# A change to a kernel

A Trainium2 kernel in raw Bass. Each change is traced through the code before it is run; then its result is given, and at the end why.

## The inputs

From the reference program:

~~~python
kernel_name = 'mk_adaln_d1_jaxref_r8_ff96c9'
~~~

The reference program's inputs, by name, type and shape:

~~~text
L0_attn_x: float32 [16, 256, 128]
L0_attn_w_q: float32 [128, 128]
L0_attn_w_k: float32 [128, 128]
L0_attn_w_v: float32 [128, 128]
L0_attn_w_o: float32 [128, 128]
L0_ffn_k0: bool [256, 512]
L0_ffn_k1: bool [512, 512]
L0_ffn_k2: bool [512, 128]
L0_ffn_s0: float32 []
L0_ffn_s1: float32 []
L0_ffn_s2: float32 []
L0_c: float32 [16, 128]
L0_wmod: float32 [128, 768]
~~~

## The kernel

This version passes the check below. Parts that the changes do not touch are left out, as marked.

~~~python
import concourse.bass as bass
from concourse import mybir
from contextlib import ExitStack
import numpy as np
BATCHES, SEQ, EMB, HEADS = 16, 256, 128, 16
HEAD_DIM = EMB // HEADS
HIDDEN = 512
LANES = 128
TILES = SEQ // LANES
PARTS = 3
PRODUCTS = [(0, 0), (0, 1), (0, 2), (1, 0), (1, 1), (2, 0)]
SHARED = (4, 5)
# ... lines 13 to 17 left out
QUADS = HEADS // QUAD
# ... lines 19 to 21 left out
QUAD_AT = TILES * QUAD * BLOCK
# ... lines 23 to 25 left out
GROUP = 4
GROUPS = BATCHES * TILES // GROUP
BLOCKS = HIDDEN // LANES
STEPS = HEADS // 2
LEAD = 4
# ... lines 31 to 39 stand in the diff
        self.slot, self.pair = k % RING, k % 2
        self.known = k if isinstance(turn, int) else None
    def plus(self, d):
        return Batch(self.turn, self.k + d)
    def exists(self):
        return self.known is None or 0 <= self.known < BATCHES
    def number(self):
        return self.turn * RING + self.k
    def count(self, each, extra):
        return self.turn * (RING * each) + (self.k * each + extra)
    def in_slot(self, each):
        return self.turn * each + (self.k // RING + 1) * each
    def early(self):
        return self.known is not None and self.known < PROLOGUE
def wait(engine, sem, value):
    if not isinstance(value, int) or value > 0:
        engine.wait_ge(sem, value)
def adaln_block(nc: bass.Bass, x, wq, wk, wv, wo, rope, eye, pick, c_t, wmod, k0, k1, k2, scales, gate_rows, out):
# ... lines 58 to 62 left out
    with ctx:
        def sb(name, shape, dt=f32):
            return ctx.enter_context(nc.sbuf_tensor(name, shape, dt))
        def ps(name, shape):
            return ctx.enter_context(nc.psum_tensor(name, shape, f32))
        def sem(name):
            return ctx.enter_context(nc.semaphore(name))
        X = sb("X", [LANES, BATCHES, TILES, EMB])
# ... lines 71 to 80 left out
        MOD = sb("MOD", [EMB, 6, BATCHES])
        PICK = sb("PICK", [LANES, 2, LANES])
        GATE = sb("GATE", [EMB, 4, 2, BATCHES])
        SCALE = sb("SCALE", [LANES, 3])
        SIGN = sb("SIGN", [LANES, 2])
        SIGN2 = sb("SIGN2", [LANES, 2, 2])
        SIZE = sb("SIZE", [LANES, 5])
# ... lines 88 to 103 left out
        VS = [sb(f"VS{r}", [LANES, QUADS * V_STEP]) for r in range(RING)]
# ... lines 105 to 118 left out
        U0 = sb("U0", [EMB, 2, HIDDEN], u8)
        U1 = sb("U1", [LANES, BLOCKS, HIDDEN], u8)
        U2 = sb("U2", [LANES, BLOCKS, EMB], u8)
        W0 = sb("W0", [EMB, HIDDEN], f32r)
        W1 = sb("W1", [LANES, BLOCKS, HIDDEN], f32r)
        W2 = sb("W2", [LANES, BLOCKS, EMB], f32r)
        FBN = sb("FBN", [LANES, GROUP, 6])
        FMV = sb("FMV", [LANES, GROUP, 2])
        FLN = sb("FLN", [LANES, 4, GROUP])
        FXH = sb("FXH", [LANES, GROUP, EMB])
        FH = sb("FH", [EMB, 2, SEQ])
        WDIFF = sb("WDIFF", [EMB, HIDDEN])
        FHHI = sb("FHHI", [EMB, 2 * SEQ], f32r)
        FHLO = sb("FHLO", [EMB, 2 * SEQ], f32r)
        HI = [sb(f"HI{n}", [LANES, BLOCKS, GROUP * LANES], f32r) for n in range(2)]
        LO = [sb(f"LO{n}", [LANES, BLOCKS, GROUP * LANES], f32r) for n in range(2)]
        FY = sb("FY", [EMB, 2, SEQ])
        OUT = sb("OUT", [LANES, GROUP, EMB])
        S1 = [ps(f"S1{n}", [LANES, 2, TILES, SEQ]) for n in range(2)]
        S2 = [ps(f"S2{n}", [LANES, TILES, SEQ]) for n in range(2)]
        OT = ps("OT", [LANES, 2, SEQ])
        P = ps("P", [LANES, 2 * SEQ])
        MT_PSUM = P[:, 0:SEQ // 2].bitcast(bf16)
        S1_BANKS = [S1[n][:, a, :, :].rearrange("p t k -> p (t k)") for n in range(2) for a in range(2)]
        S2_BANKS = [S2[n][:, :, :].rearrange("p t k -> p (t k)") for n in range(2)]
# ... lines 144 to 146 left out
        x_loaded = [sem(f"x_loaded{n}") for n in range(5)]
        eye_loaded, wqk_loaded, wv_loaded, wo_loaded = sem("eye_loaded"), sem("wqk_loaded"), sem("wv_loaded"), sem("wo_loaded")
        pick_loaded = sem("pick_loaded")
        gates_loaded, rope_loaded = sem("gates_loaded"), sem("rope_loaded")
        mod_loaded = sem("mod_loaded")
        ffn_loaded = sem("ffn_loaded")
        npart_set = sem("npart_set")
        ones_set, eyeb_set, one_set = sem("ones_set"), sem("eyeb_set"), sem("one_set")
        row_ones_set = [sem(f"row_ones_set{n}") for n in range(RING)]
        c_exp, silu_step, mod_ready, mod_step = sem("c_exp"), sem("silu_step"), sem("mod_ready"), sem("mod_step")
        mod_copied = sem("mod_copied")
        bn_ready, stats_ready, rstd_ready, var_ready, ln_step = sem("bn_ready"), sem("stats_ready"), sem("rstd_ready"), sem("var_ready"), sem("ln_step")
        xhat_ready, xT_ready, hT_ready = sem("xhat_ready"), sem("xT_ready"), sem("hT_ready")
        swapped = sem("swapped")
        q_ready, k_ready, v_ready, v_copied = sem("q_ready"), sem("k_ready"), sem("v_ready"), sem("v_copied")
        turned_q, turned_k, sum_ready = sem("turned_q"), sem("turned_k"), sem("sum_ready")
        part1, rest_ready, part2, part3 = sem("part1"), sem("rest_ready"), sem("part2"), sem("part3")
        stack_ready = [sem(f"stack_ready{n}") for n in range(RING)]
        mrows_ready = [sem(f"mrows_ready{n}") for n in range(RING)]
        norow_set = sem("norow_set")
        s1_ready, max_ready, mpart_step, mparts_ready = sem("s1_ready"), sem("max_ready"), sem("mpart_step"), sem("mparts_ready")
        mT_ready, mT_copied = sem("mT_ready"), sem("mT_copied")
        s2_ready, exp_ready, pv_ready, ot_copied = sem("s2_ready"), sem("exp_ready"), sem("pv_ready"), sem("ot_copied")
        y_turned, rden_ready, y_normed = sem("y_turned"), sem("rden_ready"), sem("y_normed")
        yT_ready, yT_copied, o_ready, x1_ready = sem("yT_ready"), sem("yT_copied"), sem("o_ready"), sem("x1_ready")
# ... lines 172 to 177 stand in the diff
        block_ready, hi_ready, lo_ready = sem("block_ready"), sem("hi_ready"), sem("lo_ready")
        y_ready, y_gated, y_back, out_ready, out_stored = (sem("y_ready"), sem("y_gated"), sem("y_back"),
                                                           sem("out_ready"), sem("out_stored"))
        STACK_DMAS = len(PRODUCTS)
        def stacked(b):
            first = 16 * STACK_DMAS
            return b.in_slot(first + 16) - 16
        X_CHUNKS = [0, 1, 2, 4, 8, 16]
        def projection_bank(b, which):
            return START[which] if b.early() else P
        def value_columns(r, first, last):
            blocks = VS[r][:, :].rearrange("p (q n) -> p q n", q=QUADS)[:, :, 0:QUAD_AT]
            return blocks.rearrange("p q (n x) -> p q n x", x=BLOCK)[:, :, :, first:last]
        def value_block(r, quad, t, c):
# ... lines 192 to 198 stand in the diff
            if layer == 0 and not (isinstance(g, int) and g == 0):
                f = (4, 0, 1, 2)[f]
            return FBANKS[f]
        block = ctx.enter_context(nc.Block())
        @block.sync
        def _(sp):
            def load_x(n):
                sp.dma_start(X[:, X_CHUNKS[n]:X_CHUNKS[n + 1]], x_v[:, X_CHUNKS[n]:X_CHUNKS[n + 1]]).then_inc(x_loaded[n], 16)
# ... lines 207 to 215 left out
            sp.dma_start(WMOD[:, 2 * EMB:6 * EMB], wmod[:, 2 * EMB:6 * EMB]).then_inc(gates_loaded, 16)
            sp.dma_start(SCALE[:, :], scales.to_broadcast([LANES, 3])).then_inc(gates_loaded, 16)
# ... lines 218 to 222 left out
            sp.dma_start(U0[:, :, :], k0.rearrange("(s p) n -> p s n", s=2)).then_inc(ffn_loaded, 16)
            sp.dma_start(U1[:, :, :], k1.rearrange("(s p) n -> p s n", s=BLOCKS)).then_inc(ffn_loaded, 16)
            sp.dma_start(U2[:, :, :], k2.rearrange("(s p) n -> p s n", s=BLOCKS)).then_inc(ffn_loaded, 16)
# ... lines 226 to 252 left out
            def iteration(b):
                prep, following = b.plus(3), b.plus(1)
                if prep.exists():
                    if b.known is None or prep.known >= RING:
                        clear_max_rows(prep)
                    swap(prep)
                if b.known == 0:
                    load_gates()
                if following.exists():
                    max_rows(following)
                if prep.exists():
                    whole_stack(prep)
# ... lines 265 to 279 left out
        def _(pool):
# ... lines 281 to 294 left out
            def normalise(b):
# ... lines 296 to 299 left out
                xs = X[:, b.known, :, :] if b.known is not None else X[:, bass.ds(b.number(), 1), :, :].rearrange("p o t e -> p (o t) e")
# ... lines 301 to 312 left out
            def rotate_and_split(b):
# ... lines 314 to 323 left out
                pool.tensor_tensor(REST[:, :, :], QK[:, :, :], QKP[b.pair][:, :, 0, :], ALU.subtract).then_inc(rest_ready, 1)
                wait(pool, rest_ready, b.count(1, 1))
                wait(pool, part2, b.count(1, 1))
                pool.tensor_tensor(QKP[b.pair][:, :, 2, :], REST[:, :, :], QKP[b.pair][:, :, 1, :],
                                   ALU.subtract).then_inc(part3, 1)
# ... lines 329 to 334 left out
            def second_part(b):
                pool.tensor_tensor(QKP[b.pair][:, :, 1, :], QK[:, :, :], QKP[b.pair][:, :, 0, :],
                                   ALU.subtract).then_inc(part2, 1)
            def split_max(b):
                wait(pool, max_ready, b.count(STEPS, STEPS))
# ... lines 340 to 344 left out
                pool.tensor_tensor(part[:, :, :, 0, :], nm, NZERO[:, :, :, :], ALU.add).then_inc(mpart_step, 1)
                wait(pool, mpart_step, b.count(3, 1))
                pool.tensor_tensor(NREST[:, :, :, :], nm, part[:, :, :, 0, :], ALU.subtract).then_inc(mpart_step, 1)
                wait(pool, mpart_step, b.count(3, 2))
                pool.tensor_tensor(part[:, :, :, 1, :], NREST[:, :, :, :], NZERO[:, :, :, :], ALU.add).then_inc(mpart_step, 1)
                wait(pool, mpart_step, b.count(3, 3))
                pool.tensor_tensor(part[:, :, :, 2, :], NREST[:, :, :, :], part[:, :, :, 1, :],
                                   ALU.subtract).then_inc(mparts_ready, 1)
            def gate_weights(b):
                wait(pool, o_ready, b.count(1, 0))
                ga = GA[:, b.known, :] if b.known is not None else GA[:, bass.ds(b.number(), 1), :].rearrange("p o e -> p (o e)")
                pool.tensor_tensor(WOG[:, :], WO[:, :], ga, ALU.mult).then_inc(wog_ready, 1)
            def iteration(b):
                tail, following, prep, ahead = b.plus(-1), b.plus(1), b.plus(3), b.plus(4)
                if tail.exists():
# ... lines 360 to 369 stand in the diff
                pool.wait_ge(f_stats, g + 1)
                if not isinstance(g, int) or g > 0:
                    pool.wait_ge(f_xhat, g)
                pool.tensor_tensor(FLN[:, 0, :], FMV[:, :, 1], CONST[:, 1, :], ALU.add).then_inc(f_ln_step, 1)
                pool.wait_ge(f_ln_step, g * 3 + 1)
                pool.tensor_tensor(FLN[:, 1, :], FLN[:, 0, :], CONST[:, 0, :], ALU.pow).then_inc(f_ln_step, 1)
                pool.wait_ge(f_ln_step, g * 3 + 2)
                pool.tensor_tensor(FLN[:, 2, :], FMV[:, :, 0], FLN[:, 1, :], ALU.mult).then_inc(f_ln_step, 1)
                pool.wait_ge(f_ln_step, g * 3 + 3)
                pool.tensor_tensor(FLN[:, 3, :], FLN[:, 2, :], CONST[:, 2, :], ALU.mult).then_inc(f_ln, 1)
            def h_low(g):
# ... lines 381 to 386 stand in the diff
            deviation(Batch(0, 0))
            pool.memset(NPART[:, :, :], 0.0).then_inc(npart_set, 1)
            pool.memset(NZERO[:, :, :, :], 0.0).then_inc(npart_set, 1)
# ... lines 390 to 403 left out
            iteration(Batch(0, 0))
            pool.wait_ge(wo_loaded, 16)
            pool.wait_ge(ga_loaded, 16)
# ... lines 407 to 425 stand in the diff
        @block.scalar
        def _(act):
            act.wait_ge(mod_loaded, 32)
# ... lines 429 to 432 left out
            def modulate(b):
                wait(act, xT_ready, b.count(1, 1))
                if b.known == 0:
                    act.wait_ge(mod_step, 2)
                act.activation(HT[:, :], P[:, 0:SEQ], ACT.Identity, bias=col(MOD, 0, b),
                               scale=col(MOD, 1, b)).then_inc(hT_ready, 1)
# ... lines 439 to 442 left out
            def copy_gates():
                act.wait_ge(gates_turned, 1)
                act.activation(GROWS[:, :], P[0:BATCHES, 0:EMB], ACT.Copy).then_inc(grows_copied, 1)
                act.wait_ge(grows_copied, 1)
                act.dma_start(gate_rows, GROWS[:, :]).then_inc(grows_stored, 16)
            def copy_v(b):
# ... lines 449 to 458 left out
            def copy_ot(b):
# ... lines 460 to 462 left out
            def copy_yt(b):
                wait(act, yT_ready, b.count(1, 1))
                wait(act, o_ready, b.count(1, 0))
                act.activation(YT[:, :], P[:, 0:SEQ], ACT.Copy).then_inc(yT_copied, 1)
            def copy_mt(b):
# ... lines 468 to 472 left out
            def iteration(b):
                tail, following, prep, ahead = b.plus(-1), b.plus(1), b.plus(3), b.plus(4)
                for s in range(STEPS):
                    exps(b, 2 * s)
                    exps(b, 2 * s + 1)
                    if tail.exists():
                        if s == ACT_AT["copy_ot"]:
                            copy_ot(tail)
                        if s == ACT_AT["copy_yt"]:
                            copy_yt(tail)
                    elif s == ACT_AT["copy_yt"]:
                        copy_gates()
                    if prep.exists() and s == ACT_AT["copy_v"]:
                        copy_v(prep)
                    if following.exists() and s == ACT_AT["copy_mt"]:
# ... lines 488 to 495 stand in the diff
                    act.wait_ge(f_hlo, g)
                for u in range(2):
                    n = g * 2 + u
                    c = slice(n, n + 1) if isinstance(g, int) else bass.ds(n, 1)
                    ins = act.activation(FH[:, u, :], turned_bank(g)[:, u * SEQ:(u + 1) * SEQ], ACT.Identity,
                                         bias=MOD[:, 3, c], scale=MOD[:, 4, c])
                ins.then_inc(f_hT, 1)
            def f_relu(g, layer, kb):
                act.wait_ge(block_ready, g * 8 + (4 * layer + kb + 1))
                act.activation(HI[layer][:, kb, :], layer_bank(g, layer, kb), ACT.Relu).then_inc(hi_ready, 1)
# ... lines 506 to 551 left out
            copy_mt(Batch(0, 0))
            iteration(Batch(0, 0))
            with act.Fori(0, 2) as turn:
                for j in range(RING):
                    iteration(Batch(turn, 1 + j))
            for b in range(9, BATCHES):
# ... lines 558 to 570 stand in the diff
                f_group(g, True)
            f_group(GROUPS - 1, False)
        @block.vector
        def _(dve):
            def at(b):
                return b.known if b.known is not None else bass.ds(b.number(), 1)
            def statistics(b):
# ... lines 578 to 580 left out
                for t in range(TILES):
                    dve.bn_stats(BN[:, t, :], X[:, at(b), t, :]).then_inc(bn_ready, 1)
# ... lines 583 to 597 left out
            def modulation_first():
                dve.wait_ge(mod_ready, 1)
                dve.tensor_copy(MOD[:, 0, :], MOD_PSUM[:, 0:BATCHES]).then_inc(mod_step, 1)
                dve.tensor_scalar(MOD[:, 1, :], MOD_PSUM[:, BATCHES:2 * BATCHES], 1.0, None, ALU.add).then_inc(mod_step, 1)
            def gates():
                dve.wait_ge(mod_copied, 1)
                dve.tensor_scalar(GATE[:, 0], MOD[:, 2:6:3, :], -1.0, None, ALU.mult)
                dve.tensor_scalar(GATE[:, 1], MOD[:, 2:6:3, :], 0.0, 2.0, ALU.is_ge, ALU.mult).then_inc(mod_step, 1)
                dve.wait_ge(mod_step, 3)
                dve.tensor_tensor(GATE[:, 2], MOD[:, 2:6:3, :], GATE[:, 0], ALU.max).then_inc(mod_step, 1)
                dve.wait_ge(mod_step, 4)
                dve.tensor_scalar(GATE[:, 3], GATE[:, 2], 0.25, None, ALU.max)
# ... lines 610 to 631 stand in the diff
                wait(dve, sum_ready, b.count(1, 0))
                dve.tensor_tensor(TURNED[:, 0, :], projection_bank(b, "q"), ROPE[:, 0, :], ALU.mult).then_inc(turned_q, 1)
            def turn_k(b):
                wait(dve, k_ready, b.count(1, 1))
                dve.tensor_tensor(TURNED[:, 1, :], projection_bank(b, "k"), ROPE[:, 1, :], ALU.mult).then_inc(turned_k, 1)
            def turn_qk(b):
# ... lines 638 to 641 left out
                dve.tensor_tensor(TURNED[:, :, :].rearrange("p a (r t) -> p a r t", r=2), qk,
                                  ROPE[:, :, :].rearrange("p a (r t) -> p a r t", r=2), ALU.mult).then_inc(turned_k, 1)
            def maxima(b, j):
# ... lines 645 to 647 left out
                dve.tensor_reduce(NMAX[:, b.pair, :, :, j].rearrange("p t a -> p a t"), S1[j % 2][:, :, :, :], AX.X, ALU.max,
                                  negate=True).then_inc(max_ready, 1)
            def normalise_y(b):
# ... lines 651 to 655 left out
                dve.tensor_tensor(YN[:, :, :].rearrange("p t (h d) -> p (t h) d", d=HEAD_DIM), y[:, :, 0:HEAD_DIM],
                                  RDEN[:, :, :].rearrange("p t h -> p (t h)").unsqueeze(2).to_broadcast(
                                      [LANES, TILES * HEADS, HEAD_DIM]), ALU.mult).then_inc(y_normed, 1)
            def add_attention(b):
                wait(dve, o_ready, b.count(1, 1))
                xs = X[:, at(b), :, :] if b.known is not None else X[:, at(b), :, :].rearrange("p o t e -> p (o t) e")
                dve.tensor_tensor(xs, P[:, 0:SEQ].rearrange("p (t e) -> p t e", t=TILES), xs,
                                  ALU.add).then_inc(x1_ready, 1)
            def iteration(b):
                tail, prep, ahead = b.plus(-1), b.plus(3), b.plus(5)
                for s in range(STEPS):
                    m = b.plus(1 + (s + LEAD) // STEPS)
                    if ahead.exists() and s == DVE_AT["statistics"] + 1:
                        ready_to_aggregate(ahead)
                    if m.exists():
                        maxima(m, (s + LEAD) % STEPS)
                    if prep.exists() and s == DVE_AT["turn"]:
                        turn_qk(prep)
                    if ahead.exists() and s == DVE_AT["statistics"]:
                        statistics(ahead)
                    if tail.exists():
                        if s == DVE_AT["y"]:
                            normalise_y(tail)
                        if s == DVE_AT["add"]:
                            add_attention(tail)
                    if ahead.exists() and s == DVE_AT["statistics"] + 1:
# ... lines 682 to 712 stand in the diff
            def f_statistics(g):
                if not isinstance(g, int) or g > 0:
                    dve.wait_ge(f_ln, g)
                for t in range(GROUP):
                    ins = dve.bn_stats(FBN[:, t, :], XF[:, tile_at(g, t), :])
                ins.then_inc(f_bn, 1)
            def f_aggregate(g):
                for t in range(GROUP):
                    ins = dve.bn_aggr(FMV[:, t, :], FBN[:, t, :])
                ins.then_inc(f_stats, 1)
            def f_normalise(g):
                dve.wait_ge(f_ln, g + 1)
                if not isinstance(g, int) or g > 0:
                    dve.wait_ge(f_xT, g)
                for t in range(GROUP):
                    ins = dve.tensor_scalar(FXH[:, t:t + 1, :], XF[:, tile_at(g, t), :], FLN[:, 1, t:t + 1],
                                            FLN[:, 3, t:t + 1], ALU.mult, ALU.add)
                ins.then_inc(f_xhat, 1)
# ... lines 731 to 742 stand in the diff
            def low(g, layer, kb):
                dve.wait_ge(hi_ready, g * 8 + (4 * layer + kb + 1))
                dve.scalar_tensor_tensor(LO[layer][:, kb, :], layer_bank(g, layer, kb), 0.0, HI[layer][:, kb, :].bitcast(f32),
                                         ALU.max, ALU.subtract).then_inc(lo_ready, 1)
            def f_output(g):
                dve.wait_ge(y_back, g + 1)
                if not isinstance(g, int) or g > 0:
                    dve.wait_ge(out_stored, g * 16)
                dve.tensor_tensor(OUT[:, :, :], OT[:, :, :].rearrange("p a (t e) -> p (a t) e", e=EMB),
                                  XF[:, tile_at(g, 0, GROUP), :], ALU.add).then_inc(out_ready, 1)
            def f_group(g, ahead):
# ... lines 754 to 760 left out
                if ahead > 1:
                    f_statistics(g + 2)
                    dve.wait_ge(f_bn, g + 3)
# ... lines 764 to 770 left out
            def sum_parts(b):
                wait(dve, turned_k, b.count(1, 1))
                wait(dve, part2, b.count(1, 0))
                dve.tensor_tensor(QK[:, :, :], TURNED[:, :, 0:SEQ], TURNED[:, :, SEQ:2 * SEQ],
                                  ALU.add).then_inc(sum_ready, 1)
            def rest_part(b):
# ... lines 777 to 779 left out
                dve.tensor_tensor(REST[:, :, :], QK[:, :, :], QKP[b.pair][:, :, 0, :], ALU.subtract).then_inc(rest_ready, 1)
# ... lines 781 to 789 left out
            first, second, third, fourth = (Batch(0, n) for n in range(4))
# ... lines 791 to 796 left out
            dve.tensor_tensor(SILU[:, 0, :], SILU[:, 2, :], CT[:, :], ALU.mult).then_inc(silu_step, 1)
# ... lines 798 to 826 left out
            iteration(Batch(0, 0))
            with dve.Fori(0, 2) as turn:
                for j in range(RING):
                    iteration(Batch(turn, 1 + j))
# ... lines 831 to 850 stand in the diff
            f_group(GROUPS - 2, 1)
            f_group(GROUPS - 1, 0)
            f_output(GROUPS - 1)
        @block.tensor
        def _(pe):
# ... lines 856 to 861 left out
            def turn_x(b):
# ... lines 863 to 867 left out
                else:
                    wait(pe, x1_ready, b.count(1, -4))
# ... lines 870 to 884 left out
            def project_v(b):
# ... lines 886 to 889 left out
                else:
                    wait(pe, yT_copied, b.count(1, -PROLOGUE))
# ... lines 892 to 897 left out
            def scores_for_max(b, j, a):
# ... lines 899 to 901 left out
                if a == 1:
                    wait(pe, max_ready, b.count(STEPS, j - 1))
# ... lines 904 to 918 left out
            def turn_max(b):
                wait(pe, mparts_ready, b.count(1, 1))
                if b.known == 0:
                    pe.wait_ge(hT_ready, PROLOGUE + 1)
                    pe.wait_ge(eyeb_set, 1)
                elif b.plus(2).exists():
# ... lines 925 to 930 stand in the diff
                ins.then_inc(mT_ready, 1)
            def weigh_values(b, quad):
                wait(pe, exp_ready, b.count(HEADS, QUAD * quad + QUAD))
# ... lines 934 to 948 left out
            def turn_y(b):
                wait(pe, ot_copied, b.count(1, 1))
                if b.plus(4).exists():
# ... lines 952 to 957 stand in the diff
                        ins = pe.transpose(P[:, at:at + LANES], OTS[:, part, t * LANES:(t + 1) * LANES], PICK[:, part, :])
                ins.then_inc(y_turned, 1)
            def turn_y_back(b):
                wait(pe, y_normed, b.count(1, 1))
                for t in range(TILES):
                    ins = pe.transpose(P[:, t * LANES:(t + 1) * LANES], YN[:, t, :], EYE[:, :])
                ins.then_inc(yT_ready, 1)
            def project_out(b):
                wait(pe, wog_ready, b.count(1, 1))
                wait(pe, yT_copied, b.count(1, 1))
# ... lines 968 to 973 left out
            def turn_gates():
                pe.wait_ge(turned_k, PROLOGUE + 1)
                pe.wait_ge(mod_step, 6)
                pe.transpose(P[0:BATCHES, 0:EMB], MOD[:, 2, :], EYE[:, :]).then_inc(gates_turned, 1)
            def iteration(b):
                tail, following, prep, ahead = b.plus(-1), b.plus(1), b.plus(3), b.plus(4)
                for s in range(STEPS):
                    m, j = b.plus(1 + (s + LEAD) // STEPS), (s + LEAD) % STEPS
                    shifted_scores(b, 2 * s)
                    if m.exists():
                        scores_for_max(m, j, 1)
                    shifted_scores(b, 2 * s + 1)
                    if m.exists():
                        scores_for_max(m, j, 0)
                    if prep.exists() and s == PE_AT["qk"]:
                        project_qk(prep)
                    if tail.exists():
                        if s == PE_AT["last_values"]:
                            weigh_values(tail, 3)
                        if s == PE_AT["turn_y"]:
                            turn_y(tail)
                    elif s == PE_AT["gates"]:
                        turn_gates()
                    if s in PE_AT["values"]:
                        weigh_values(b, PE_AT["values"].index(s))
                    if tail.exists():
                        if s == PE_AT["turn_y_back"]:
                            turn_y_back(tail)
                        if s == PE_AT["out"]:
                            project_out(tail)
                    if prep.exists() and s == PE_AT["v"]:
                        project_v(prep)
                    if following.exists() and s == PE_AT["turn_max"]:
# ... lines 1007 to 1021 stand in the diff
                    pe.wait_ge(f_hT, g)
                for t in range(GROUP):
                    ins = pe.transpose(turned_bank(g)[:, t * LANES:(t + 1) * LANES], FXH[:, t, :], EYE[:, :])
# ... lines 1025 to 1030 stand in the diff
                    if f > 0 and not (isinstance(g, int) and g == 0):
                        pe.wait_ge(lo_ready, g * 8 + (f - 4))
# ... lines 1033 to 1048 stand in the diff
                for kb in range(BLOCKS):
                    pe.wait_ge(lo_ready, g * 8 + (kb + 5))
                    pe.matmul(P[:, :], W2[:, kb, :], HI[1][:, kb, :], start=(kb == 0), stop=False)
                    ins = pe.matmul(P[:, :], W2[:, kb, :], LO[1][:, kb, :], start=False, stop=(kb == BLOCKS - 1))
# ... lines 1053 to 1072 left out
            for n in range(PROLOGUE):
# ... lines 1074 to 1085 left out
                if n == 1:
                    pe.wait_ge(gates_loaded, 32)
# ... lines 1088 to 1103 left out
            with pe.Fori(0, 2) as turn:
                for j in range(RING):
                    iteration(Batch(turn, 1 + j))
            for b in range(9, BATCHES):
# ... lines 1108 to 1123 stand in the diff
                f_group(g, True)
            f_group(GROUPS - 1, False)
            f_turn_back(GROUPS - 1)
def rope_table():
# ... lines 1128 to 1145 left out
        pick.append(np.eye(LANES, dtype=np.float32)[:, order])
# ... lines 1147 to 1180 left out
~~~

## The check

Each version is built for the chip and then run in the instruction-level simulator with its race detector on. The run must end, and the outputs must be finite and agree with the reference within bounds. A version can fail by a data race, a semaphore race, a deadlock, NaN or inf, wrong values, a read of memory that it has not written, or a refusal by the build. The simulator fills memory that was never written with NaN and refuses most reads of bytes that still belong to an earlier tile.

## Change 1, to the kernel above

~~~diff
--- before.py
+++ after.py
@@ -31,9 +31,16 @@
 PROLOGUE = 3
 FIRST_X = 4
 PE_AT = dict(qk=0, values=(3, 5, 7), last_values=1, turn_y=2, turn_y_back=3, v=4, turn_max=5, out=6, turn_x=7, gates=3)
-ACT_AT = dict(copy_ot=1, copy_yt=3, copy_v=4, copy_mt=5, modulate=7, f_mod=7)
+ACT_AT = dict(copy_ot=1, copy_yt=3, copy_v=4, copy_mt=5, modulate=7)
 DVE_AT = dict(turn=0, statistics=5, y=2, add=6)
-FIRST_AT = dict(blocks=(4, 4, 5, 6))
+LAST = BATCHES - 1
+SIGNS, WIDE, NARROW = 9, 10, 11
+STATISTICS_AT = {0: (LAST - 4, 5), 1: (LAST - 3, 5), 2: (LAST, 3)}
+TURN_AT = {0: (LAST - 2, 4), 1: (LAST, 0)}
+HIGH_AT = {0: (LAST - 2, 5), 1: (LAST, 1)}
+LAYER0_STEP = 4
+LAYER1_AT = {0: ((0, 0, 4),), 2: ((1, 0, 2),), 4: ((1, 2, 4), (2, 0, 2)), 6: ((2, 2, 4),)}
+SPLIT1_AT = {1: 0, 5: 1, 7: 2}
 class Batch:
     def __init__(self, turn, k):
         self.turn, self.k = turn, k
@@ -172,6 +179,7 @@
         gates_turned, grows_copied, wog_ready = sem("gates_turned"), sem("grows_copied"), sem("wog_ready")
         grows_stored, ga_loaded = sem("grows_stored"), sem("ga_loaded")
         fw_ready = sem("fw_ready")
+        f_scaled = sem("f_scaled")
         f_bn, f_stats, f_ln_step, f_ln = sem("f_bn"), sem("f_stats"), sem("f_ln_step"), sem("f_ln")
         f_xhat, f_xT, f_hT, f_hhi, f_hlo = sem("f_xhat"), sem("f_xT"), sem("f_hT"), sem("f_hhi"), sem("f_hlo")
         sign_step, wdiff_ready = sem("sign_step"), sem("wdiff_ready")
@@ -192,7 +200,7 @@
             at = QUAD_AT * quad + BLOCK * (QUAD * t + c) + (USED * quad if quad == PACKED else 0)
             return VS[r][:, at:at + BLOCK]
         def turned_bank(g):
-            return S1_BANKS[3] if isinstance(g, int) and g == 0 else S2_BANKS[1]
+            return P if isinstance(g, int) and g in TURN_AT else S2_BANKS[1]
         def x_chunk(b):
             return max(n for n in range(5) if X_CHUNKS[n] <= b)
         def layer_bank(g, layer, f):
@@ -360,10 +368,25 @@
                     gate_weights(tail)
                 if ahead.exists():
                     normalise(ahead)
-                if b.known == BATCHES - 2:
+                if b.known == SIGNS:
+                    signs()
+                if b.known == WIDE:
+                    wide_weights()
+                if b.known == NARROW:
+                    narrow_weights()
+                if b.known == LAST - 3:
                     f_norm(0)
+                if b.known == LAST - 2:
+                    f_normalise(0)
+                if b.known == LAST - 1:
+                    f_normalise(1)
                 if following.exists():
                     split_max(following)
+                if b.known == LAST - 2:
+                    f_norm(1)
+                    h_low(0)
+                if b.known == LAST:
+                    h_low(1)
                 if prep.exists():
                     rotate_and_split(prep)
             def f_norm(g):
@@ -381,6 +404,41 @@
                 pool.wait_ge(f_hhi, g + 1)
                 pool.tensor_tensor(FHLO[:, :], FH[:, :, :].rearrange("p a t -> p (a t)"),
                                    FHHI[:, :].bitcast(f32), ALU.subtract).then_inc(f_hlo, 1)
+            def f_normalise(g):
+                pool.wait_ge(f_ln, g + 1)
+                if g > 0:
+                    pool.wait_ge(f_xT, g)
+                xs = X[:, :, :, :].rearrange("p b t e -> p (b t) e")[:, g * GROUP:(g + 1) * GROUP, :]
+                column = [FLN[:, n, :].unsqueeze(2).to_broadcast([LANES, GROUP, EMB]) for n in range(4)]
+                pool.tensor_tensor(FXH[:, :, :], xs, column[1], ALU.mult).then_inc(f_scaled, 1)
+                pool.wait_ge(f_scaled, g + 1)
+                pool.tensor_tensor(FXH[:, :, :], FXH[:, :, :], column[3], ALU.add).then_inc(f_xhat, 1)
+            def signs():
+                pool.wait_ge(gates_loaded, 32)
+                pool.wait_ge(mod_step, 6)
+                pool.tensor_scalar(MOD[:, 4, :], MOD[:, 4, :], 1.0, None, ALU.add)
+                pool.tensor_scalar(SIGN[:, :], SCALE[:, 0:2], 0.0, 2.0, ALU.is_ge, ALU.mult).then_inc(sign_step, 1)
+                pool.wait_ge(sign_step, 1)
+                pool.tensor_scalar(SIGN[:, :], SIGN[:, :], -1.0, None, ALU.add).then_inc(sign_step, 1)
+                pool.wait_ge(sign_step, 2)
+                pool.tensor_tensor(SIZE[:, 0:2], SCALE[:, 0:2], SIGN[:, :], ALU.mult)
+                pool.tensor_scalar(SIGN2[:, 0, :], SIGN[:, :], 2.0, None, ALU.mult)
+                pool.tensor_scalar(SIGN2[:, 1, :], SIGN[:, :], -1.0, None, ALU.mult).then_inc(sign_step, 1)
+                pool.wait_ge(sign_step, 3)
+                pool.tensor_scalar(SIZE[:, 2:3], SIZE[:, 0:1], SIZE[:, 1:2], 8.0, ALU.mult, ALU.mult).then_inc(sign_step, 1)
+                pool.wait_ge(sign_step, 4)
+                pool.tensor_tensor(SIZE[:, 3:4], SIZE[:, 2:3], SCALE[:, 2:3], ALU.mult).then_inc(sign_step, 1)
+                pool.wait_ge(sign_step, 5)
+                pool.tensor_scalar(MOD[:, 5, :], MOD[:, 5, :], SIZE[:, 3:4], None, ALU.mult).then_inc(mod_step, 1)
+            def wide_weights():
+                pool.wait_ge(ffn_loaded, 48)
+                pool.tensor_scalar(W1[:, :, :], U1[:, :, :], SIGN2[:, 0, 1:2], SIGN2[:, 1, 1:2],
+                                   ALU.mult, ALU.add).then_inc(fw_ready, 1)
+            def narrow_weights():
+                pool.tensor_scalar(W2[:, :, :], U2[:, :, :], 2.0, -1.0, ALU.mult, ALU.add).then_inc(fw_ready, 1)
+                pool.tensor_tensor(WDIFF[:, :], U0[:, 0, :], U0[:, 1, :], ALU.subtract).then_inc(wdiff_ready, 1)
+                pool.wait_ge(wdiff_ready, 1)
+                pool.tensor_scalar(W0[:, :], WDIFF[:, :], SIGN[:, 0:1], None, ALU.mult).then_inc(fw_ready, 1)
             pool.memset(ST[0][:, :, 0, :].bitcast(f32), 0.0)
             pool.memset(ST[0][:, :, 1, :].bitcast(f32), TWO_BF16_ONES).then_inc(row_ones_set[0], 1)
             pool.wait_ge(row_ones_set[0], 1)
@@ -407,19 +465,9 @@
             with pool.Fori(0, 2) as turn:
                 for j in range(RING):
                     iteration(Batch(turn, 1 + j))
-            for b in range(9, 14):
+            for b in range(9, BATCHES):
                 iteration(Batch(0, b))
-            pool.wait_ge(ffn_loaded, 48)
-            pool.wait_ge(sign_step, 5)
-            pool.tensor_scalar(W1[:, :, :], U1[:, :, :], SIGN2[:, 0, 1:2], SIGN2[:, 1, 1:2],
-                               ALU.mult, ALU.add).then_inc(fw_ready, 1)
-            pool.tensor_scalar(W2[:, :, :], U2[:, :, :], 2.0, -1.0, ALU.mult, ALU.add).then_inc(fw_ready, 1)
-            iteration(Batch(0, 14))
-            h_low(0)
-            iteration(Batch(0, 15))
-            f_norm(1)
-            gate_weights(Batch(0, 15))
-            h_low(1)
+            gate_weights(Batch(0, LAST))
             with pool.Fori(2, GROUPS) as g:
                 f_norm(g)
                 h_low(g)
@@ -488,8 +536,9 @@
                         copy_mt(following)
                     if ahead.exists() and s == ACT_AT["modulate"]:
                         modulate(ahead)
-                    if b.known == BATCHES - 2 and s == ACT_AT["f_mod"]:
-                        f_mod(0)
+                    for g in TURN_AT:
+                        if (b.known, s) == TURN_AT[g]:
+                            f_mod(g)
             def f_mod(g):
                 act.wait_ge(f_xT, g + 1)
                 if not isinstance(g, int) or g > 0:
@@ -558,13 +607,9 @@
                 iteration(Batch(0, b))
             last = Batch(0, BATCHES - 1)
             copy_ot(last)
-            f_mod(1)
-            f_relu(0, 1, 0)
+            f_relu(1, 0, 0)
             copy_yt(last)
-            f_relu(0, 1, 1)
-            f_relu(0, 1, 2)
-            f_relu(0, 1, 3)
-            for kb in range(BLOCKS):
+            for kb in range(1, BLOCKS):
                 f_relu(1, 0, kb)
             f_gate(0)
             with act.Fori(1, GROUPS - 1) as g:
@@ -610,22 +655,6 @@
                 dve.tensor_scalar(GATE[:, 0], GATE[:, 1], -1.0, None, ALU.add).then_inc(mod_step, 1)
                 dve.wait_ge(mod_step, 5)
                 dve.tensor_tensor(MOD[:, 2:6:3, :], GATE[:, 0], GATE[:, 3], ALU.mult).then_inc(mod_step, 1)
-            def signs():
-                dve.tensor_scalar(MOD[:, 4, :], MOD[:, 4, :], 1.0, None, ALU.add)
-                dve.tensor_scalar(SIGN[:, :], SCALE[:, 0:2], 0.0, 2.0, ALU.is_ge, ALU.mult).then_inc(sign_step, 1)
-                dve.wait_ge(sign_step, 1)
-                dve.tensor_scalar(SIGN[:, :], SIGN[:, :], -1.0, None, ALU.add).then_inc(sign_step, 1)
-                dve.wait_ge(sign_step, 2)
-                dve.tensor_tensor(SIZE[:, 0:2], SCALE[:, 0:2], SIGN[:, :], ALU.mult)
-                dve.tensor_scalar(SIGN2[:, 0, :], SIGN[:, :], 2.0, None, ALU.mult)
-                dve.tensor_scalar(SIGN2[:, 1, :], SIGN[:, :], -1.0, None, ALU.mult).then_inc(sign_step, 1)
-                dve.wait_ge(sign_step, 3)
-                dve.tensor_scalar(SIZE[:, 2:3], SIZE[:, 0:1], SIZE[:, 1:2], 8.0, ALU.mult, ALU.mult).then_inc(sign_step, 1)
-                dve.wait_ge(sign_step, 4)
-                dve.tensor_tensor(SIZE[:, 3:4], SIZE[:, 2:3], SCALE[:, 2:3], ALU.mult).then_inc(sign_step, 1)
-                dve.wait_ge(sign_step, 5)
-                dve.wait_ge(mod_step, 6)
-                dve.tensor_scalar(MOD[:, 5, :], MOD[:, 5, :], SIZE[:, 3:4], None, ALU.mult).then_inc(mod_step, 1)
             def turn_q(b):
                 wait(dve, q_ready, b.count(1, 1))
                 wait(dve, part1, b.count(1, 0))
@@ -682,31 +711,22 @@
                         aggregate(ahead)
                     if b.known == 0 and s == 1:
                         gates()
-                    if b.known == BATCHES - 3 and s == 0:
-                        signs()
-                    if b.known == BATCHES - 3 and s == 4:
-                        weights()
-                    if b.known == BATCHES - 2:
-                        if s == 0:
-                            dve.wait_ge(x1_ready, 4)
-                            f_statistics(0)
-                        if s == 1:
-                            dve.wait_ge(f_bn, 1)
-                            f_aggregate(0)
-                        if s == 4:
-                            f_normalise(0)
-                        if s == 5:
-                            f_statistics(1)
-                        if s == 7:
-                            dve.wait_ge(f_bn, 2)
-                            f_aggregate(1)
-                    if b.known == BATCHES - 1:
-                        if s == 0:
-                            h_high(0)
-                        for f in range(BLOCKS):
-                            if s == FIRST_AT["blocks"][f]:
-                                high(0, 0, f)
-                                low(0, 0, f)
+                    for g, (batch, step) in STATISTICS_AT.items():
+                        if (b.known, s) == (batch, step):
+                            dve.wait_ge(x1_ready, 2 * (g + 1))
+                            f_statistics(g)
+                        if (b.known, s) == (batch, step + 1):
+                            dve.wait_ge(f_bn, g + 1)
+                            f_aggregate(g)
+                    if b.known == LAST - 1 and s >= LAYER0_STEP:
+                        high(0, 0, s - LAYER0_STEP)
+                        low(0, 0, s - LAYER0_STEP)
+                    if b.known == LAST and s in SPLIT1_AT:
+                        high(0, 1, SPLIT1_AT[s])
+                        low(0, 1, SPLIT1_AT[s])
+                    for g in HIGH_AT:
+                        if (b.known, s) == HIGH_AT[g]:
+                            h_high(g)
             def tile_at(g, t, n=1):
                 return slice(g * GROUP + t, g * GROUP + t + n) if isinstance(g, int) else bass.ds(g * GROUP + t, n)
             XF = X[:, :, :, :].rearrange("p b t e -> p (b t) e")
@@ -731,12 +751,6 @@
             def h_high(g):
                 dve.wait_ge(f_hT, g + 1)
                 dve.tensor_copy(FHHI[:, :], FH[:, :, :].rearrange("p a t -> p (a t)")).then_inc(f_hhi, 1)
-            def weights():
-                dve.wait_ge(ffn_loaded, 48)
-                dve.wait_ge(sign_step, 5)
-                dve.tensor_tensor(WDIFF[:, :], U0[:, 0, :], U0[:, 1, :], ALU.subtract).then_inc(wdiff_ready, 1)
-                dve.wait_ge(wdiff_ready, 1)
-                dve.tensor_scalar(W0[:, :], WDIFF[:, :], SIGN[:, 0:1], None, ALU.mult).then_inc(fw_ready, 1)
             def high(g, layer, kb):
                 dve.wait_ge(block_ready, g * 8 + (4 * layer + kb + 1))
                 dve.tensor_scalar(HI[layer][:, kb, :], layer_bank(g, layer, kb), 0.0, None, ALU.max).then_inc(hi_ready, 1)
@@ -831,20 +845,14 @@
             for b in range(9, BATCHES):
                 iteration(Batch(0, b))
             last = Batch(0, BATCHES - 1)
-            f_normalise(1)
+            high(0, 1, 3)
+            low(0, 1, 3)
             normalise_y(last)
-            low(0, 1, 0)
-            h_high(1)
-            dve.wait_ge(x1_ready, BATCHES - 1)
-            f_statistics(2)
-            dve.wait_ge(f_bn, 3)
-            low(0, 1, 1)
-            f_aggregate(2)
+            low(1, 0, 0)
+            low(1, 0, 1)
+            low(1, 0, 2)
+            low(1, 0, 3)
             add_attention(last)
-            low(0, 1, 2)
-            low(0, 1, 3)
-            for kb in range(BLOCKS):
-                low(1, 0, kb)
             dve.wait_ge(x1_ready, BATCHES)
             with dve.Fori(1, GROUPS - 2) as g:
                 f_group(g, 2)
@@ -925,6 +933,8 @@
                     wait(pe, v_copied, b.count(1, 3))
                 else:
                     wait(pe, yT_copied, b.count(1, -1))
+                if b.known == TURN_AT[0][0] + 1:
+                    pe.wait_ge(f_hT, 1)
                 for t in range(TILES):
                     ins = pe.transpose(MT_PSUM[:, t * LANES:(t + 1) * LANES],
                                        NPART[:, t, :], EYEB[:, :])
@@ -952,6 +962,8 @@
                     wait(pe, turned_k, b.count(1, 5))
                 else:
                     wait(pe, x1_ready, b.count(1, 0))
+                if b.known == TURN_AT[1][0] - 1:
+                    pe.wait_ge(f_hT, 2)
                 for t in range(TILES):
                     for part in range(2):
                         at = (t * HEADS + part * PACKED * QUAD) * USED
@@ -1007,15 +1019,19 @@
                         turn_max(following)
                     if ahead.exists() and s == PE_AT["turn_x"]:
                         turn_x(ahead)
-                    if b.known == BATCHES - 2 and s == PE_AT["turn_x"]:
-                        pe.wait_ge(max_ready, STEPS * BATCHES)
+                    if (b.known, s) == TURN_AT[0]:
+                        pe.wait_ge(yT_copied, LAST - 2)
                         f_turn(0)
-                    if b.known == BATCHES - 1:
-                        if s == FIRST_AT["blocks"][0]:
-                            pe.wait_ge(fw_ready, 3)
-                        for f in range(BLOCKS):
-                            if s == FIRST_AT["blocks"][f]:
-                                f_layer0(0, (f,))
+                    if (b.known, s) == TURN_AT[1]:
+                        pe.wait_ge(x1_ready, LAST - 1)
+                        f_turn(1)
+                    if b.known == LAST - 1 and s >= LAYER0_STEP:
+                        f = s - LAYER0_STEP
+                        pe.wait_ge(max_ready, STEPS * BATCHES - (1 if f < 2 else 0))
+                        f_layer0(0, (f,))
+                    if b.known == LAST:
+                        for f, first, end in LAYER1_AT.get(s, ()):
+                            f_layer1(0, f, range(first, end))
             def f_turn(g):
                 pe.wait_ge(f_xhat, g + 1)
                 if not isinstance(g, int) or g > 0:
@@ -1025,6 +1041,8 @@
                 ins.then_inc(f_xT, 1)
             def f_layer0(g, blocks=range(BLOCKS)):
                 if 0 in blocks:
+                    if isinstance(g, int) and g == 0:
+                        pe.wait_ge(fw_ready, 3)
                     pe.wait_ge(f_hhi, g + 1)
                     pe.wait_ge(f_hlo, g + 1)
                 for f in blocks:
@@ -1033,16 +1051,17 @@
                     w = W0[:, f * LANES:(f + 1) * LANES]
                     pe.matmul(layer_bank(g, 0, f), w, FHHI[:, :], start=True, stop=False)
                     pe.matmul(layer_bank(g, 0, f), w, FHLO[:, :], start=False, stop=True).then_inc(block_ready, 1)
-            def f_layer1(g, f):
+            def f_layer1(g, f, blocks=range(BLOCKS)):
                 if f == 0 and not (isinstance(g, int) and g == 0):
                     pe.wait_ge(lo_ready, g * 8 + 2)
-                for kb in range(BLOCKS):
+                for kb in blocks:
                     if f == 0:
                         pe.wait_ge(lo_ready, g * 8 + (kb + 1))
                     w = W1[:, kb, f * LANES:(f + 1) * LANES]
                     pe.matmul(layer_bank(g, 1, f), w, HI[0][:, kb, :], start=(kb == 0), stop=False)
                     ins = pe.matmul(layer_bank(g, 1, f), w, LO[0][:, kb, :], start=False, stop=(kb == BLOCKS - 1))
-                ins.then_inc(block_ready, 1)
+                if BLOCKS - 1 in blocks:
+                    ins.then_inc(block_ready, 1)
             def f_layer2(g):
                 if not isinstance(g, int) or g > 0:
                     pe.wait_ge(y_gated, g)
@@ -1108,16 +1127,15 @@
                 iteration(Batch(0, b))
             last = Batch(0, BATCHES - 1)
             weigh_values(last, 3)
+            f_layer1(0, 3)
             pe.wait_ge(exp_ready, HEADS * BATCHES)
-            f_turn(1)
-            f_layer1(0, 0)
+            f_layer0(1, (0,))
             turn_y(last)
-            f_layer1(0, 1)
+            f_layer0(1, (1,))
+            f_layer0(1, (2,))
             turn_y_back(last)
-            f_layer1(0, 2)
+            f_layer0(1, (3,))
             project_out(last)
-            f_layer1(0, 3)
-            f_layer0(1)
             pe.wait_ge(x1_ready, BATCHES)
             f_layer2(0)
             with pe.Fori(1, GROUPS - 1) as g:
~~~

### Trace

**Step 1. The hunks in order.**
- Constants: `FIRST_AT` and `f_mod` go; `LAST=15` and the schedule tables come in.
- Semaphore `f_scaled` is new.
- `turned_bank(0)` and `turned_bank(1)` become `P` (were `S1_BANKS[3]`, `S2_BANKS[1]`).
- Pool `iteration`: `signs` at 9, `wide_weights` at 10, `narrow_weights` at 11, `f_norm(0)` at 12, `f_normalise(0)`, `f_norm(1)`, `h_low(0)` at 13, `f_normalise(1)` at 14, `h_low(1)` at 15.
- New Pool functions touch FXH, MOD, SIGN, SIZE, SIGN2, W0, W1, W2, WDIFF. The Pool tail is shortened.
- ACT: `f_mod(0)` at (13,4), `f_mod(1)` at (15,0). The tail drops `f_relu(0,1,*)` and moves `f_relu(1,0,0)` before `copy_yt(last)`.
- DVE: loses `signs`, `weights`, `f_normalise(0/1)`; gains `high/low(0,1,0)` to `high/low(0,1,2)`, `h_high(1)` and `f_statistics(2)` inside iterations, and `high/low(0,1,3)` in the tail.
- PE: waits on `f_hT` in `turn_max` and `turn_y`; turns, layer 0 and split layer 1 move into iterations; the tail is reordered.

**Step 2. Signs and weights on Pool.** Is MOD complete at batch 9? `pool.wait_ge(mod_step, 6)` follows DVE's increments 3, 4, 5, 6, and DVE itself had waited on `mod_copied`. Increment 7 comes from Pool after its wait on 6, so `turn_gates`' wait on 6 cannot take it early. SCALE is covered by `gates_loaded` 32. The `sign_step` waits 1 to 5 are all present. `fw_ready` gets three increments (W1, W2, W0), and PE waits for 3 in `f_layer0(0, (0,))`. U0 is covered by the Pool wait on `ffn_loaded` 48 at batch 10. All operands are in SBUF, which Pool may use, and every core reads its own partitions here.

**Step 3. Statistics and FLN.** DVE (11,5) waits `x1_ready` 2, and batches 0 and 1 are tiles 0..3. (12,5) waits 4; (15,3) waits 6. `f_statistics(1)` waits `f_ln` 1, so FMV has been read by `f_norm(0)`. `f_norm(1)` waits `f_xhat` 1, after both reads of FLN in `f_normalise(0)`. `f_statistics(2)` waits `f_ln` 2, given at Pool batch 13. `f_normalise(1)` waits `f_xT` 1 before overwriting FXH. These close.

**Step 4. P at f_turn(0), (13,4).** The preceding user is `turn_y_back(12)` at step 3, read by `copy_yt(12)`, which takes `yT_copied` to 13. PE waits `LAST - 2` = 13. No `project_qk` or `project_v` remains at 13, since prep is 16. The next user is `turn_max(14)`, whose test `b.known == 14` adds `wait_ge(f_hT, 1)`. Closed by that line.

**Step 5. P at f_turn(1), (15,0).** The preceding user is `project_out(13)` at (14,6), read by `add_attention(13)`, giving `x1_ready` 14; PE waits 14. The next is `turn_y(14)` at (15,2), with `wait_ge(f_hT, 2)`. FH is reused only after `f_hlo` 1, given by Pool at 13. FHHI is rewritten by DVE at (15,1), after DVE waited `block_ready` 4 at (14,7), so PE's reads have ended. FHLO follows through `f_hhi` 2.

**Step 6. Deadlock at 13 and 14?** DVE (13,5) needs `f_hT` 1 from ACT (13,4), which needs PE (13,4), which needs `f_xhat` 1. Pool gives that before `split_max(14)` and `h_low(0)`. PE (14,5) needs `mparts_ready` 16; Pool reaches it once `f_ln` 2, `f_xT` 1 and `max_ready` 128 stand (DVE (14,3)). No cycle shows.

**Step 7. Layer 0, then layer 1, of group 0.** At (14,4..7) PE waits `max_ready` 127 for blocks 0 and 1, 128 for 2 and 3. j=6 uses S1[0] and j=7 uses S1[1]. That fits FBANKS starting with the S1 banks in order; the line defining FBANKS is left out. Layer 1 block 0 at (15,0) waits `lo_ready` 1..4. Block 1 is split over steps 2 and 4, block 2 over 4 and 6; each keeps one bank, one `start` at kb=0 and one increment at kb=3. `block_ready` reaches 5, 6, 7, then 8 by `f_layer1(0, 3)`. DVE takes them at (15,1), (15,5), (15,7) and in the tail.

**Step 8. Who increments hi_ready now?** In the old code DVE gave 1..4 and ACT gave 5..8 and then 9..12. ACT's fifth needed `block_ready` 5, hence `lo_ready` 4, hence DVE's first four. In the new code DVE gives 1..8 (`high(0,0,*)`, `high(0,1,*)`), and ACT gives 9 by `f_relu(1, 0, 0)`. Is ACT's ninth ordered after DVE's eighth?

`f_relu` waits only `block_ready` 1*8+0+0+1 = 9. That comes from PE's `f_layer0(1, (0,))`, which follows `f_layer1(0, 3)` and `exp_ready` 256, and waits `f_hhi` 2 and `f_hlo` 2. Those two were given around DVE (15,1). For f=0 there is no `lo_ready` wait: the guard is `if f > 0`. `f_layer1(0, 3)` waits no `lo_ready` either, that wait being under `f == 0`. ACT's `copy_ot(last)` has left-out lines, but its input comes from `weigh_values`, and `turn_y(last)` stands behind block 9 on PE. Nothing printed puts DVE's tail before block 9.

**Step 9. Consequence with numbers.** After `high(0,1,2)` the count is 7. DVE issues `high(0, 1, 3)`, then `low(0, 1, 3)` waits `hi_ready >= 0*8 + 4+3+1 = 8`. If ACT's relu completes first, the count is 8 before `high(0,1,3)` has written HI[1][:,3,:]. The wait passes and the low part may read unwritten or in-flight data. The Trainium skill's Vector page says consecutive DVE operations without a satisfied semaphore do not make a read after write safe. If DVE lags further, the wait for 7 in `low(0,1,2)` can be met the same way. One wait can thus be met by different increments from two unordered engines.

**Step 10. Remaining places.** `f_xhat` is also split, Pool 1 and 2, DVE 3. DVE's third waits `f_ln` 3, which follows Pool's wait on `f_xhat` 2, so it is ordered. `lo_ready` is all DVE. In the tail `f_layer0(1, (1,))` waits `lo_ready` 5, (2,) waits 6 and (3,) waits 7, all supplied by DVE before or during its tail; DVE's `normalise_y(last)` needs `turn_y(last)`, which stands behind block 9 only. No deadlock.

**Step 11. Weighing.** P, FH and FXH reuse appear covered. The one open fault is `hi_ready`: increments 8 (DVE) and 9 (ACT) are unordered while DVE waits for 8. The underlying read of HI[1] could be reported as a data race, but the semaphore is the root and is likely met first. The forecast is a semaphore race.

Verdict before the run: it fails with a semaphore race (chance of passing: 12 in 100).

### Result

The version was refused by the build.

~~~text
AssertionError: tensor_tensor on nc.gpsimd: subtract with in0 dt.uint8, in1 dt.uint8 and out dt.float32 has no Pool-engine datapath: with a floating-point out the Pool engine runs only pow, or add, subtract and mult on floating-point inputs (neuron-cc: NCC_IBIR766 "the Pool engine only supports pow/add/subtract/mult for float TensorTensor", or NCC_IXCG966 / NCC_IXCG083 when in0 is a 32- or 64-bit integer); use nc.vector.tensor_tensor
  line 287, in adaln_block: @block.gpsimd
  line 469, in _: iteration(Batch(0, b))
  line 376, in iteration: narrow_weights()
  line 439, in narrow_weights: pool.tensor_tensor(WDIFF[:, :], U0[:, 0, :], U0[:, 1, :], ALU.subtract).then_inc(wdiff_ready, 1)
~~~

## Trying a fix

The message refuses `pool.tensor_tensor(WDIFF[:, :], U0[:, 0, :], U0[:, 1, :], ALU.subtract)`, line 439 in `narrow_weights`: both inputs are uint8, the output is float32, and a Pool `tensor_tensor` has no datapath for a subtract of those dtypes. Change 1 moved this line from DVE's `weights`. Step 2 checked its memory and waits, not its dtypes. The printed Pool multiplies of `U1` and `U2` are `tensor_scalar`, as `W1` and `W2` already were. A repair can supply `WDIFF` from an engine with that datapath; DVE ran this very line before, so only it returns, one batch ahead of Pool's wait on `wdiff_ready`. Step 8's `hi_ready` fault is open too: ACT's ninth increment is not ordered after DVE's eighth, so in this patch ACT waits for 8 first.

~~~diff
--- before.py
+++ after.py
@@ -437,5 +437,4 @@
             def narrow_weights():
                 pool.tensor_scalar(W2[:, :, :], U2[:, :, :], 2.0, -1.0, ALU.mult, ALU.add).then_inc(fw_ready, 1)
-                pool.tensor_tensor(WDIFF[:, :], U0[:, 0, :], U0[:, 1, :], ALU.subtract).then_inc(wdiff_ready, 1)
                 pool.wait_ge(wdiff_ready, 1)
                 pool.tensor_scalar(W0[:, :], WDIFF[:, :], SIGN[:, 0:1], None, ALU.mult).then_inc(fw_ready, 1)
@@ -608,4 +607,5 @@
             last = Batch(0, BATCHES - 1)
             copy_ot(last)
+            act.wait_ge(hi_ready, 8)
             f_relu(1, 0, 0)
             copy_yt(last)
@@ -712,4 +712,7 @@
                     if b.known == 0 and s == 1:
                         gates()
+                    if b.known == WIDE and s == 4:
+                        dve.wait_ge(ffn_loaded, 48)
+                        dve.tensor_tensor(WDIFF[:, :], U0[:, 0, :], U0[:, 1, :], ALU.subtract).then_inc(wdiff_ready, 1)
                     for g, (batch, step) in STATISTICS_AT.items():
                         if (b.known, s) == (batch, step):
~~~

DVE subtracts at batch 10 after `ffn_loaded` 48; Pool's batch 11 waits for `wdiff_ready` 1, and Pool's batch 10 does not need it, so no cycle arises. ACT's wait for `hi_ready` 8 puts its ninth increment behind the eight that DVE's waits count. DVE reaches the eighth from `block_ready` 8, which PE gives without that relu. The remaining risk is a race or bank conflict in the new schedule that the refusal hid, partly in left-out lines. Chance of passing: 77 in 100.

The patched version passed the check.

The run confirms that the build accepts the patched version and that the check then finds no fault in it; it was not run on a chip. The patch cures the dtype fault. It gives up one part of the change, the `WDIFF` subtract on Pool, which goes back to DVE. By the message, Pool could keep the work by multiplying both planes of `U0` into floating-point tiles with `tensor_scalar` and subtracting those, but no run shown tests that. No run tested `act.wait_ge(hi_ready, 8)` alone, so its need is not proven. The case for it also rests partly on `copy_ot(last)`, whose lines are left out.

## Why change 1 failed

The deciding rule comes from the builder's message: a Pool `tensor_tensor` is judged by its op and the dtypes of its operands together, and uint8 inputs subtracted into a floating-point output have no Pool datapath. Before the change the subtraction stood in `weights()` on `dve`, so that rule never met it, while the printed Pool lines touched uint8 data only through `tensor_scalar`.

On a chip. The build refuses this version, so no program exists and nothing reaches a chip.

The trace in hindsight. Step 2 went wrong: "All operands are in SBUF, which Pool may use". It checked memory and semaphores, and never the dtype against the op. The printed declarations show that the moved line combines uint8 inputs with a float output, but the rule against it on Pool needed knowledge of the builder. Step 11's "The one open fault is `hi_ready`" was therefore false as well, and its forecast of a semaphore race named the wrong kind of failure.

Steps 8 and 9 named a second fault: DVE's eighth and ACT's ninth `hi_ready` increments are unordered while DVE waits for 8. The build stopped before any simulation, and the patched version already carries a wait that orders them. So no run shown here confirms or refutes it, nor Step 9's aside about the wait for 7.

To carry over. When a `tensor_tensor` moves from `dve` to `pool`, check its op together with the declared dtype of every input and output, because, by the message for `tensor_tensor` on `nc.gpsimd`, with a floating-point out it runs only `pow`, or add, subtract and mult, and these three are refused when both inputs are uint8.
